# A change to a kernel

A Trainium2 kernel in raw Bass. Each change is traced through the code before it is run; then its result is given, and at the end why.

## The inputs

From the reference program:

~~~python
kernel_name = 'mk_perceiver_d2_seqx_r8_ce5e40'
~~~

The reference program's inputs, by name, type and shape:

~~~text
x: float32 [8, 64, 256]
ctx_2048: float32 [8, 128, 256]
L0_xattn_Wq: float32 [256, 256]
L0_xattn_bq: float32 [256]
L0_xattn_Wkv: float32 [256, 512]
L0_xattn_bkv: float32 [512]
L0_xattn_Wp: float32 [256, 256]
L0_xattn_bp: float32 [256]
L0_attn_Wq: float32 [256, 2048]
L0_attn_Wk: float32 [256, 2048]
L0_attn_Wv: float32 [256, 2048]
L0_attn_Wo: float32 [2048, 256]
L0_attn_lambda_init: float32 [16]
L0_ffn_w_gate: float32 [256, 8]
L0_ffn_w_gate_up: float32 [8, 256, 256]
L0_ffn_w_down: float32 [8, 128, 256]
L0_ffn_w_sh_gate_up: float32 [256, 1024]
L0_ffn_w_sh_down: float32 [512, 256]
L1_xattn_q_w: float32 [256, 2048]
L1_xattn_q_b: float32 [2048]
L1_xattn_k_w: float32 [256, 2048]
L1_xattn_k_b: float32 [2048]
L1_xattn_v_w: float32 [256, 2048]
L1_xattn_v_b: float32 [2048]
L1_xattn_ki_w: float32 [256, 2048]
L1_xattn_ki_b: float32 [2048]
L1_xattn_vi_w: float32 [256, 2048]
L1_xattn_vi_b: float32 [2048]
L1_xattn_o_w: float32 [2048, 256]
L1_xattn_o_b: float32 [256]
L1_xattn_nq_s: float32 [2048]
L1_xattn_nkt_s: float32 [2048]
L1_xattn_nki_s: float32 [2048]
L1_attn_W_latent: float32 [256, 128]
L1_attn_b_latent: float32 [128]
L1_attn_W_d: float32 [256, 2048]
L1_attn_b_d: float32 [2048]
L1_attn_W_proj: float32 [2048, 256]
L1_attn_b_proj: float32 [256]
L1_ffn_Wg: float32 [8, 256]
L1_ffn_w1: float32 [8, 704, 256]
L1_ffn_w3: float32 [8, 704, 256]
L1_ffn_w2: float32 [8, 256, 704]
~~~

## The kernel

This version passes the check below. Parts that the changes do not touch are left out, as marked.

~~~python
from contextlib import ExitStack
import numpy as np
import concourse.bass as bass
from concourse import mybir
ALU = mybir.AluOpType
ACT = mybir.ActivationFunctionType
AX = mybir.AxisListType
F32 = mybir.dt.float32
F32R = mybir.dt.float32r
BF16 = mybir.dt.bfloat16
I16 = mybir.dt.int16
I32 = mybir.dt.int32
U32 = mybir.dt.uint32
P = 128
D = 256
C2 = D // P
B, T = 8, 64
NT = B * T // P
NTOK = B * T
S = 128
NKT = B
# ... lines 22 to 25 left out
E0, E1 = 8, 8
CH0 = 12
CH1 = 11
CHUNKS = 6
# ... lines 30 to 35 stand in the diff
SENT = -3.0e38
WA, WB = 768, 512
L0A = (0, 16, 512, 256)
VG = 4
# ... lines 40 to 53 left out
    def up(self):
        self.n += 1
        return self.base + self.n
def build(nc, x_in, ctx_in, w_x0, w_l0a, w_l0f, w_l1p, w_l1x, w_l1a, w_l1f, gates, vecs, rows, ident_in, mask_in, rope_in, rotm_in, wl_in, out):
    with ExitStack() as top:
        def sem(name):
            return top.enter_context(nc.semaphore(name))
        def sb(name, shape, dt=F32, ctx=top):
            return ctx.enter_context(nc.sbuf_tensor(name, shape, dt))
        ps = top.enter_context(nc.psum_tensor("ps", [P, 8, 512], F32))
        x = sb("x", [P, NT, D])
        xn = sb("xn", [P, NT, D])
# ... lines 66 to 72 left out
        ident = sb("ident", [P, P])
# ... lines 74 to 82 left out
        gate = sb("gate", [P, 2, C2, 8])
# ... lines 84 to 86 left out
        xg = sb("xg", [P, GATHERS, D], ctx=mw)
        xgt = sb("xgt", [P, 2, C2, P], ctx=mw)
        act_g = sb("act_g", [P, 2, WIDE], ctx=mw)
        hx = sb("hx", [P, WIDE], ctx=mw)
        hx_hi = sb("hx_hi", [P, 2, WIDE], F32R, mw)
        hx_lo = sb("hx_lo", [P, 2, WIDE], F32R, mw)
        og = sb("og", [P, 2, D], ctx=mw)
        place_j = sb("place_j", [P, 8, P], F32R, mw)
# ... lines 95 to 100 left out
        ctx = sb("ctx", [P, NKT, D])
        below = sb("below", [P, P], BF16)
        ones_bf = sb("ones_bf", [P, P], BF16)
        before = sb("before", [P, NT, 8], BF16)
        count_j = sb("count_j", [P, P], I32)
# ... lines 106 to 139 left out
        x0 = {n: sem("x0_" + n) for n in (
            "wx_hi", "filled", "mm", "ke", "ve", "dve", "q2", "vr", "vq", "qrep", "kint", "kd", "k1", "kres", "k2", "krep", "idbf", "vti", "vi_t", "vi", "pta",
            "turn", "qkt", "s", "nm", "nb", "e", "pt", "pv", "rs", "out", "y", "at_t", "at_hi", "at_lo")}
# ... lines 143 to 145 left out
        ff = {n: sem("ff_" + n) for n in ("lg", "dve", "shift", "e", "comb", "gates", "g", "sg", "h", "hhi", "hlo", "ev")}
        l1 = {n: sem("l1_" + n) for n in ("set", "sqq", "kst", "qst", "sqk", "acck", "accq", "accp", "ms", "var", "placed", "s", "se", "dve", "sh", "e", "p", "t", "te", "u", "uhi", "ulo", "ohi", "olo")}
        la = {n: sem("la_" + n) for n in ("wl", "tab", "kd", "km", "lt", "lte", "dve", "q", "qm", "qe", "s", "sh", "e", "p", "t", "te", "pv", "ohi", "olo")}
        again = {
# ... lines 150 to 156 stand in the diff
        gather_landed = [sem("gather_landed_%d" % r) for r in range(GATHERS)]
        added = sem("added")
        sums_set, xn_stored, WV = wv_hi, wv_lo, H // VG
        def mo_at(name, n):
            return again[name][1] + n
# ... lines 162 to 176 left out
        def token_halves(pe, n):
            if n is None:
                return [slice(0, NTOK)]
            return first_halves(pe, n)
        def first_halves(pe, n):
            for k in range(2):
                pe.wait_ge(ln_lo, 2 * n + k - 1)
                yield slice(k * NTOK // 2, (k + 1) * NTOK // 2)
        def apart(eng):
            eng.sem_inc(passed, 1)
        def load_block(sp, n, k, m, src, stage, skip=0, first=False):
# ... lines 188 to 198 left out
        def load_first(sp, src, stage, skip=0):
# ... lines 200 to 309 left out
        def ln_dve_split(dve, n, base=0):
            for j in range(2):
                bank, hi, lo = ln_views(j, base)
                dve.wait_ge(ln_hi, 2 * n + j + 1)
                nc.vector.tensor_tensor(lo, bank, hi.bitcast(F32), ALU.subtract).then_inc(ln_lo, 1)
# ... lines 315 to 322 left out
        def busy(pe, bank, count):
            for _ in range(count):
                nc.tensor.matmul(ps[:, bank, :], ident_bf[:], ident_bf[:].unsqueeze(1).broadcast_to([P, 4, P]), start=True, stop=True)
# ... lines 326 to 337 left out
        def ln_act(act, n, base=0):
            for j in range(2):
                bank, hi, _ = ln_views(j, base)
                act.wait_ge(ln_t, 2 * n + j + 1)
                nc.scalar.activation(hi, bank, ACT.Copy).then_inc(ln_hi, 1)
# ... lines 343 to 366 left out
        def flat(ap):
            return ap.rearrange("p a b -> p (a b)")
# ... lines 369 to 378 left out
        pt = sb("pt", [P, RING, B * S], BF16, m0)
# ... lines 380 to 389 left out
        vi = sb("vi", [P, NKT, D], BF16, m0)
        qkt = sb("qkt", [P, 2, NTOK + B * S], BF16, m0)
        ei = flat(kres[:]).bitcast(I16).rearrange("p (r n) -> p r n", r=RING)
        vf = acc[:].rearrange("p (c n) -> p c n", c=C2)
        nm = sb("nm", [P, 3], ctx=m0)
        nb = sb("nb", [P, 3], ctx=m0)
# ... lines 396 to 419 left out
        h_hi = sb("h_hi", [P, 2, 512], F32R, m2)
        h_lo = sb("h_lo", [P, 2, 512], F32R, m2)
# ... lines 422 to 427 left out
        sq = flat(soft[:])
        rk = flat(xn[:, 2:4, :]).rearrange("p (g k) -> p g k", g=4)
# ... lines 430 to 440 left out
        dtl = sb("dtl", [P, NT, P], ctx=m4)
        m4.close()
        mc.close()
# ... lines 444 to 451 stand in the diff
        chosen = sb("chosen", [P, NT, 8], BF16, m5)
        chosen4 = sb("chosen4", [P, NT, 8, 4], BF16, m5)
        shift = sb("shift", [P, NT, 8], ctx=m5)
        over = sb("over", [32, P], BF16, m5)
        slot1 = sb("slot1", [P, NT, 8], ctx=m5)
        own = sb("own", [P, 3, NT], ctx=m5)
        own_i = sb("own_i", [P, 2 * NT], I32, m5)
        own_tile = sb("own_tile", [P, 2 * NT], I32, m5)
        own_row = sb("own_row", [P, 2 * NT], I32, m5)
        in_tile = sb("in_tile", [P, 2 * NT, SLOTS], ctx=m5)
        token_v = sb("token_v", [P, 2 * NT, SLOTS], F32R, m5)
        tile_at = sb("tile_at", [P, SLOTS], ctx=m5)
        begun = sb("begun", [P, SLOTS, 8], ctx=m5)
        begun_sum = sb("begun_sum", [P, SLOTS], ctx=m5)
        expert_of = sb("expert_of", [P, SLOTS], I32, m5)
        gather_idx = sb("gather_idx", [P, SLOTS], U32, m5)
        scatter_idx = sb("scatter_idx", [P, SLOTS], U32, m5)
        unused = sb("unused", [P, SLOTS], ctx=m5)
        second = sb("second", [P, NT, 8], ctx=m5)
        own_w = sb("own_w", [P, 2, NT], ctx=m5)
        own_w_hi = sb("own_w_hi", [P, 2 * NT], F32R, m5)
        own_w_lo = sb("own_w_lo", [P, 2 * NT], F32R, m5)
        weight_v = sb("weight_v", [P, 2 * NT, 2 * SLOTS], F32R, m5)
        slot_w = sb("slot_w", [P, SLOTS], ctx=m5)
# ... lines 476 to 482 stand in the diff
        sums_d = nc.dram_tensor("sums_d", (NTOK + P, D), F32)
        mu = ExitStack()
        ptx = sb("ptx", [P, 2, 4, 2, 2 * T], ctx=mu)
# ... lines 486 to 488 left out
        def setup_sync(sp):
            sp.dma_start(row[:], rows).then_inc(row_loaded, 16)
            sp.dma_start(x[:, 0:2, :], x_in[:, 0:2, :]).then_inc(x_loaded[0], 16)
            sp.dma_start(ident[:], ident_in).then_inc(ident_loaded, 16)
# ... lines 493 to 500 left out
            for dst, src in ((vec, vecs), (mask, mask_in), (rope, rope_in), (gate, gates), (rotm, rotm_in), (wl, wl_in)):
# ... lines 502 to 507 left out
        def setup_pool(pool):
# ... lines 509 to 514 left out
            nc.gpsimd.tensor_tensor(row_lo, row[:, 0:2 * D], row_hi.bitcast(F32), ALU.subtract).then_inc(row_lo_done, 1)
# ... lines 516 to 521 left out
        row_hi, row_lo, row_one = wa_hi[0:1, 0, 0:2 * D], wa_lo[0:1, 0, 0:2 * D], wa_hi[0:1, 1, 0:P]
# ... lines 523 to 527 left out
        def l0x_pe_before(pe):
            def context(h):
                pe.wait_ge(ctx_loaded[h], 16)
                for c in range(C2):
                    for k in range(4):
                        last = nc.tensor.transpose(ps[:, CT_BANK[h] + c, k * P:(k + 1) * P], ctx[:, 4 * h + k, c * P:(c + 1) * P], ident[:])
# ... lines 534 to 593 left out
        def l0x_turn_values(pe, c):
            pe.wait_ge(x0["vti"], 2 * (c + 1))
            pe.wait_ge(x0["qkt"], (3, 6)[c])
            for k in range(NKT):
                last = nc.tensor.transpose(bank_bf(1)[:, k * P:(k + 1) * P], vti[:, c, k * P:(k + 1) * P], ident_bf[:])
            last.then_inc(x0["vi_t"], 1)
# ... lines 600 to 602 left out
        def l0x_turn(pe, pair, part):
            if pair and part:
                pe.wait_ge(x0["qkt"], 2 * pair + part)
            if pair == 1:
                pe.wait_ge(x0["qkt"], 2)
            if (pair, part) in ((1, 1), (3, 0)):
                pe.wait_ge(x0["vi"], pair // 2 + 1)
# ... lines 610 to 613 left out
            last.then_inc(x0["turn"], 1)
# ... lines 615 to 620 left out
        def l0x_pe_unit(pe, n):
            k, a, t, pair, u = n % 8, (n % 8) // 4, n % 4, n // 8, (n // 8) % 2
            if n < UNITS:
                if k == 0 and n:
                    pe.wait_ge(x0["qkt"], 2 * pair + 2)
# ... lines 626 to 629 left out
                for j in range(2):
                    if n == 0:
                        pe.wait_ge(x0["qkt"], j + 1)
# ... lines 633 to 635 left out
            if n >= VL:
# ... lines 637 to 639 left out
                if kp == 0 and q % 4 == 0:
                    pe.wait_ge(x0["vi"], q // 4 + 1)
                if n - VL in ACT_CASTS:
                    pe.wait_ge(x0["pta"], ACT_CASTS.index(n - VL) + 1)
                else:
                    pe.wait_ge(x0["pt"], n - VL + 1 - sum(m < n - VL for m in ACT_CASTS))
# ... lines 646 to 655 left out
        def l0x_out(pe, c, tiles):
            pe.wait_ge(x0["at_lo"], c + 1)
# ... lines 658 to 661 left out
        def l0x_pe(pe):
            l0x_pe_before(pe)
            for n in range(UNITS + VL):
# ... lines 665 to 667 left out
                if n == UNITS:
                    pe.wait_ge(x0["qkt"], H)
# ... lines 670 to 688 left out
        def wx_low(pool, k, n):
            pool.wait_ge(x0["wx_hi"], n)
            cols = slice(k * D, (k + 1) * D)
            nc.gpsimd.tensor_tensor(wx_lo[:, :, cols], wx[:, :, cols], wx_hi[:, :, cols].bitcast(F32), ALU.subtract).then_inc(wx_split, 1)
        def l0x_pool_units(pool):
            def unit(n):
# ... lines 695 to 698 left out
                nc.gpsimd.tensor_copy(pt[:, r, :], pti[:, r, :]).then_inc(x0["pt"], 1)
            def bias(n):
                col, b = 2 * (n // 8) + (n % 4) * H + n % 8 // 4, n % 3
                pool.wait_ge(x0["nm"], n + 1)
                if n >= 3:
                    pool.wait_ge(x0["e"], n - 2)
                nc.gpsimd.tensor_scalar(nb[:, b:b + 1], nm[:, b:b + 1], qs[:, col:col + 1], LN255, ALU.mult, ALU.add).then_inc(x0["nb"], 1)
            def value_ints(c, j):
                pool.wait_ge(x0["vq"], c + 1)
                nc.gpsimd.tensor_tensor(vti[:, c, j * 512:(j + 1) * 512], vf[:, c, j * 512:(j + 1) * 512], rnd[:, :].broadcast_to([P, 512]), ALU.subtract).then_inc(x0["vti"], 1)
            for n in range(UNITS + CAST):
# ... lines 710 to 715 left out
                if n == 5:
                    pool.wait_ge(row_hi_done, 4)
                    nc.gpsimd.tensor_tensor(out_lo, row[:, R_BP:R_BP + D], out_hi.bitcast(F32), ALU.subtract).then_inc(row_lo_done, 1)
# ... lines 719 to 722 left out
        def l0x_sync(sp):
            for n in range(UNITS):
                r = n % RING
                sp.wait_ge(x0["e"], n + 1)
                if n >= RING:
                    sp.wait_ge(x0["pt"], n - RING + 1)
                sp.dma_start_transpose(pti[:, r, :].rearrange("p (k q) -> p k q", q=P), ei[:, r, :]).then_inc(turned_in[r], 16)
        def l0x_act(act):
            act.wait_ge(row_loaded, 16)
            act.wait_ge(set_up, 1)
            nc.scalar.activation(row_one, ones[0:1, :], ACT.Copy).then_inc(row_hi_done, 1)
            nc.scalar.activation(row_hi, row[:, 0:2 * D], ACT.Copy).then_inc(row_hi_done, 1)
            act.wait_ge(wk_loaded, 16)
            nc.scalar.activation(wx_hi[:, :, D:2 * D], wx[:, :, D:2 * D], ACT.Copy).then_inc(x0["wx_hi"], 1)
            def weights_hi(k):
                nc.scalar.activation(wx_hi[:, :, k * D:(k + 1) * D], wx[:, :, k * D:(k + 1) * D], ACT.Copy).then_inc(x0["wx_hi"], 1)
            for h in range(2):
                act.wait_ge(ct_t, h + 1)
                nc.scalar.activation(ct_hi[:, :, 512 * h:512 * (h + 1)], ps[:, CT_BANK[h]:CT_BANK[h] + 2, :], ACT.Copy).then_inc(ct_hi_done, 1)
            act.wait_ge(wx_loaded, 16)
            weights_hi(2)
            for j in range(2):
                bank = ln_views(j, CT_BANK[0])[0]
                act.wait_ge(ln_t, j + 1)
                nc.scalar.activation(xt_full[:, :, 2 * j * P:2 * (j + 1) * P].rearrange("p c (t n) -> p t c n", n=P), bank, ACT.Copy).then_inc(ln_hi, 1)
            weights_hi(3)
            nc.scalar.activation(out_one, ones[0:1, :], ACT.Copy).then_inc(row_hi_done, 1)
            nc.scalar.activation(out_hi, row[:, R_BP:R_BP + D], ACT.Copy).then_inc(row_hi_done, 1)
# ... lines 751 to 755 left out
            def values(c):
                act.wait_ge(x0["mm"], 4 + c)
                nc.scalar.activation(vf[:, c, :], flat(ps[:, V_BANK[c]:V_BANK[c] + 2, :]), ACT.Identity, bias=vec[:, XVB + c:XVB + c + 1]).then_inc(x0["ve"], 1)
            def key_part(r, j):
                ready, src, done = (x0["kd"], kf, x0["k1"]) if r == 0 else (x0["kres"], kres, x0["k2"])
                act.wait_ge(ready, j + 1)
                nc.scalar.activation(slot_of(k_rep, r, 4 * j), head_bits(src, 4 * j), ACT.Copy).then_inc(done, 1)
# ... lines 763 to 768 left out
            for r in range(1, 3):
                nc.scalar.activation(slot_of(q_rep, r, 0), slot_of(q_rep, 0, 0), ACT.Copy).then_inc(x0["qrep"], 1)
            key_part(1, 0)
            key_part(1, 1)
            for part in range(2):
                cols = slice(PART * P * part, min(PART * P * (part + 1), NTOK + B * S))
                act.wait_ge(x0["turn"], part + 1)
# ... lines 776 to 779 left out
            def unit(n):
# ... lines 781 to 787 left out
                nc.scalar.activation(ei[:, n % RING, :], slot(n), ACT.Exp, bias=nb[:, n % 3:n % 3 + 1],
                                     scale=qs[:, col:col + 1], accum_out=sums[:, u, k:k + 1]).then_inc(x0["e"], 1)
# ... lines 790 to 882 left out
                nc.vector.tensor_copy(qkt[:, pair % 2, cols], turn_bank(pair, part)[:, 0:cols.stop - cols.start]).then_inc(x0["qkt"], 1)
# ... lines 884 to 897 left out
                    nc.vector.tensor_reduce(nm[:, n % 3:n % 3 + 1], slot(n), AX.X, ALU.max, negate=True).then_inc(x0["nm"], 1)
# ... lines 899 to 904 left out
                nc.vector.scalar_tensor_tensor(xt_lo[:, c, :], ps[:, 1 + c, :], vs[:, c:c + 1], xt_hi[:, c, :].bitcast(F32), ALU.mult, ALU.subtract).then_inc(x0["at_lo"], 1)
# ... lines 906 to 914 left out
                    nc.vector.tensor_copy(vi[:, :, k * P:(k + 1) * P], bank_bf(1).rearrange("p (k d) -> p k d", d=P)).then_inc(x0["vi"], 1)
# ... lines 916 to 1190 left out
        def ffn_down(m, u, bank, r0, r1, first, final, closing=False):
# ... lines 1192 to 1231 left out
        def l0f_pe(pe):
            ln_pe(pe, 2, 4, idle=(2, 10, 2, 2))
            pe.wait_ge(ff["gates"], 2)
            def down(m, u):
# ... lines 1236 to 1573 left out
        def l1x_dve(dve):
# ... lines 1575 to 1588 left out
                nc.vector.tensor_copy(per_p[:, 0:1], idx_p[:, 0:1]).then_inc(mo["table"], 1)
                dve.wait_ge(mo["table"], mo_at("table", 1))
                nc.vector.tensor_scalar(idx_p[:, 1:2], idx_p[:, 0:1], 3, None, ALU.bitwise_and).then_inc(mo["table"], 1)
                dve.wait_ge(mo["table"], mo_at("table", 2))
                nc.vector.tensor_scalar(per_p[:, 1:2], idx_p[:, 1:2], float(P), 0.5, ALU.mult, ALU.add).then_inc(mo["table"], 1)
                nc.vector.tensor_scalar(per_p[:, 3:4], idx_p[:, 1:2], 0.0, None, ALU.is_equal).then_inc(mo["table"], 1)
                dve.wait_ge(mo["table"], mo_at("table", 4))
                nc.vector.tensor_tensor(per_p[:, 1:2], per_p[:, 1:2], per_p[:, 3:4], ALU.subtract).then_inc(mo["table"], 1)
                nc.vector.tensor_scalar(per_p[:, 2:3], per_p[:, 0:1], float(NTOK + 1), None, ALU.add).then_inc(mo["table"], 1)
                nc.vector.tensor_scalar(per_p[:, 4:5], per_p[:, 0:1], float(P // 2), None, ALU.is_ge).then_inc(mo["table"], 1)
                nc.vector.tensor_scalar(per_p[:, 5:6], per_p[:, 0:1], float(P // 2), None, ALU.is_lt).then_inc(mo["table"], 1)
                nc.vector.tensor_scalar(below[:], count_j[:], per_p[:, 0:1], None, ALU.is_ge).then_inc(mo["table"], 1)
                nc.vector.tensor_scalar(before[:], count_j[:, 0:32].rearrange("p (e k) -> p e k", k=4)[:, :, 0].unsqueeze(1).broadcast_to([P, NT, 8]), per_p[:, 0:1], float(P), ALU.is_gt, ALU.mult).then_inc(mo["table"], 1)
# ... lines 1602 to 1634 left out
            def scaled(m, u):
                nc.vector.tensor_tensor(mx[:, 4 * u:4 * u + 4], mx[:, 4 * u:4 * u + 4], rms[:, NKT:NKT + NT], ALU.mult).then_inc(l1["sh"], 1)
            def weights(m, u):
# ... lines 1638 to 1642 left out
            def mixed(pair, c):
                dve.wait_ge(l1["uhi"], 2 * pair + c + 1)
                nc.vector.tensor_tensor(by_pair(u_lo, c), mixed_in_bank(), by_pair(u_hi, c).bitcast(F32), ALU.subtract).then_inc(l1["ulo"], 1)
            def outs(h, u):
                dve.wait_ge(l1["ohi"], h + 1)
                nc.vector.scalar_tensor_tensor(ot_lo[:, u, 0, :], ps[:, VALUE_BANK[u], :], vec[:, bass.ds(h + VB, 1)], ot_hi[:, u, 0, :].bitcast(F32), ALU.add, ALU.subtract).then_inc(l1["olo"], 1)
# ... lines 1649 to 1679 left out
            nc.vector.tensor_tensor(rk, rk, rms[:, NKT:NKT + NT].unsqueeze(2).broadcast_to([P, NT, S]), ALU.mult).then_inc(l1["placed"], 1)
            dve.wait_ge(l1["placed"], 2)
# ... lines 1682 to 1807 left out
        def l1a_act(act):
# ... lines 1809 to 1813 left out
            def table(k, n):
# ... lines 1815 to 1822 left out
            nc.scalar.activation(parts[:], ps[:, 2, 2 * T:2 * T + H + 2], ACT.Copy).then_inc(la["tab"], 1)
# ... lines 1824 to 1827 left out
            nc.scalar.activation(lat[:].rearrange("p t d -> p (t d)"), ps[:, 3, :], ACT.Copy).then_inc(la["lte"], 1)
            def turned(j):
                act.wait_ge(la["t"], j + 1)
                nc.scalar.activation(flat(dtl[:]), ps[:, 2, :], ACT.Copy).then_inc(la["te"], 1)
# ... lines 1832 to 1860 left out
        def l1a_dve(dve):
# ... lines 1862 to 1864 left out
            def keys():
# ... lines 1866 to 1870 left out
                nc.vector.tensor_tensor(flat(krot[:]), flat(krot[:]), flat(kodd[:]), ALU.add).then_inc(la["km"], 1)
# ... lines 1872 to 1874 left out
            def rotated(j):
                dve.wait_ge(la["qm"], 2 * j + 2)
                nc.vector.tensor_tensor(flat(qrot[:]), flat(qrot[:]), flat(qodd[:]), ALU.add).then_inc(la["qe"], 1)
            def outs(j, u):
                dve.wait_ge(la["ohi"], j + 1)
                for a in range(2):
                    last = nc.vector.tensor_tensor(by_batch(ot_lo[:, u, a, :]), banks45f(a),
                                                   by_batch(ot_hi[:, u, a, :]).bitcast(F32), ALU.subtract)
                last.then_inc(la["olo"], 1)
            def shifted(j):
                c = Count(count_of(j))
                dve.wait_ge(la["s"], j + 1)
                if j not in MASK_PE:
                    nc.vector.tensor_tensor(groups(st), groups(ps[:, 3, :]), mask[:].unsqueeze(1).broadcast_to([P, 8, T]), ALU.add).then_inc(la["dve"], 1)
                    dve.wait_ge(la["dve"], c.up())
                nc.vector.tensor_reduce(mx[:], groups(masked_of(j)), AX.X, ALU.max, negate=True).then_inc(la["dve"], 1)
                dve.wait_ge(la["dve"], c.up())
                nc.vector.tensor_scalar(mx[:], mx[:], HD ** -0.5, None, ALU.mult).then_inc(la["sh"], 1)
            def weights(j, u):
# ... lines 1894 to 1902 left out
            for j in range(STEPS):
# ... lines 1904 to 1909 left out
                weights(j, j % 2)
# ... lines 1911 to 1916 left out
        def slot_of_tile(m):
            return (m - 1) % RAWS
        def tiles_sync(sp):
            def load_tile(r, slot, first):
                sp.dma_start(tw[:, slot, :, :], w_l1f[bass.ds(first, CHUNKS)].rearrange("k p m -> p k m")).then_inc(tile_loaded[r], 16)
# ... lines 1922 to 1926 left out
            for k in range(2):
                sp.wait_ge(ln_xn, 2 * 5 + k + 1)
                sp.dma_start(xn_d[k * 2 * P:(k + 1) * 2 * P].rearrange("(t p) d -> p t d", p=P), xn[:, 2 * k:2 * k + 2, :]).then_inc(xn_stored, 16)
            sp.wait_ge(mo["expert"], mo_at("expert", 1))
            for m in range(1, TILES):
                r = m % RAWS
                e = sp.value_load(expert_of[0:1, m:m + 1], min_val=0, max_val=E1 - 1)
                if m >= RAWS:
                    sp.wait_ge(mo["up"], mo_at("up", m - RAWS + 1))
                    sp.wait_ge(mo["dw_lo"], mo_at("dw_lo", m - RAWS + 1))
                pair = e // 2
# ... lines 1938 to 1944 stand in the diff
                sp.dma_start(out[:, 2 * k:2 * k + 2, :], x[:, 2 * k:2 * k + 2, :]).then_inc(stored, 16)
            sp.wait_ge(stored, 32)
        def up_banks(m):
            return 3 * (m % 2)
        def up_gate(m, g):
            return flat(ps[:, up_banks(m):up_banks(m) + 3, :])[:, g * WIDE:(g + 1) * WIDE]
        def l1f_pe(pe):
            ln_pe(pe, 5, 4, idle=(2, 10, 2, 2))
            for k in range(2):
                pe.wait_ge(ln_hi, 2 * 5 + k + 1)
                for t in half(k):
                    for c in range(C2):
                        last = nc.tensor.matmul(ps[:, 6, 8 * t:8 * t + 8], xt_full[:, c, t * P:(t + 1) * P], gate[:, 1, c, :], start=c == 0, stop=c == 1)
            last.then_inc(mo["logits"], 1)
            busy(pe, 2, 8)
            pe.wait_ge(mo["chosen"], mo_at("chosen", 1))
            pe.wait_ge(mo["table"], mo_at("table", 10))
            ranks = ps[:, 7, 0:8 * NT].rearrange("p (t e) -> p t e", t=NT)
            nc.tensor.matmul(ranks, below[:], chosen[:], start=True, stop=False, skip_group_check=True)
            for t in range(1, NT):
                nc.tensor.matmul(ranks[:, t:NT, :], ones_bf[:], chosen[:, 0:NT - t, :], start=False, stop=False, skip_group_check=True)
            pe.wait_ge(mo["chosen"], mo_at("chosen", 2))
            for t in range(NT):
                last = nc.tensor.matmul(ps[0:32, 6, 0:P], chosen4[:, t, :, :].rearrange("p e k -> p (e k)"), ones_bf[:], start=t == 0, stop=t == NT - 1)
            last.then_inc(mo["counts"], 1)
            pe.wait_ge(mo["over"], mo_at("over", 1))
# ... lines 1971 to 1993 stand in the diff
                pe.wait_ge(mo["x_copied"], mo_at("x_copied", m + 1))
                pe.wait_ge(tile_loaded[r], TURNED + 16 * (m // RAWS + 1))
                if m >= 2:
                    pe.wait_ge(mo["h"], mo_at("h", m - 1))
                for g in range(2):
# ... lines 1999 to 2004 stand in the diff
                pe.wait_ge(mo["dw_lo"], mo_at("dw_lo", m + 1))
                pe.wait_ge(mo["h_lo"], mo_at("h_lo", m + 1))
                if m:
                    pe.wait_ge(mo["scaled"], mo_at("scaled", m))
                for k in range(CHUNKS):
# ... lines 2010 to 2034 stand in the diff
                pool.wait_ge(mo["scaled"], mo_at("scaled", m + 1))
                if m:
                    pool.wait_ge(added, 16 * m)
                else:
                    pool.wait_ge(sums_set, WV + 32)
                nc.gpsimd.indirect_dma_start(sums_d[:, :], bass.IndirectOffsetOnAxis(scatter_idx[:, m:m + 1], 0), og[:, m % 2, :], None, compute_op=ALU.add).then_inc(added, 16)
# ... lines 2041 to 2050 stand in the diff
                    gather(m + 3)
        def l1f_act(act):
            def x_copy(m):
# ... lines 2054 to 2064 stand in the diff
                nc.scalar.activation(act_g[:, m % 2, P:WIDE - P], up_gate(m, 0)[:, P:WIDE - P], ACT.Silu).then_inc(mo["gate"], 1)
            def h_high(m):
                act.wait_ge(mo["h"], mo_at("h", m + 1))
                if m >= 2:
                    act.wait_ge(mo["down"], mo_at("down", m - 1))
                nc.scalar.activation(hx_hi[:, m % 2, :], hx[:], ACT.Copy).then_inc(mo["h_hi"], 1)
            def down_high(m):
                r, u = m % RAWS, m % 2
                act.wait_ge(tile_loaded[r], TURNED + 16 * (m // RAWS + 1))
                if m >= 2:
                    act.wait_ge(mo["down"], mo_at("down", m - 1))
                nc.scalar.activation(dw_hi[:, u, :, :], tw[:, slot_of_tile(m), :, 4 * P:6 * P], ACT.Copy).then_inc(mo["dw_hi"], 1)
            load_table(act, ACT.Silu)
            down_high(0)
            for j in range(2):
                act.wait_ge(ln_t, 2 * 5 + j + 1)
                nc.scalar.activation(xt_full[:, :, 2 * j * P:2 * (j + 1) * P].rearrange("p c (t n) -> p t c n", n=P), ln_views(j, 4)[0], ACT.Copy).then_inc(ln_hi, 1)
            act.wait_ge(mo["shift"], mo_at("shift", 1))
            nc.scalar.activation(shift[:], shift[:], ACT.Tanh).then_inc(mo["tanh"], 1)
            x_copy(0)
            act.wait_ge(mo["masks"], mo_at("masks", 2))
            for m in range(TILES):
# ... lines 2087 to 2095 stand in the diff
            nc.vector.memset(logit[:, :, 8:16], SENT)
            dve.wait_ge(mo["table"], mo_at("table", 10))
            nc.vector.tensor_scalar(tile_at[:], count_j[:, 0:SLOTS], float(P), None, ALU.mult).then_inc(mo["table"], 1)
            ln_dve_norm(dve, 5)
# ... lines 2100 to 2106 left out
            nc.vector.tensor_tensor(shift[:], best[:, :, 0:1].broadcast_to([P, NT, 8]), best[:, :, 1:2].broadcast_to([P, NT, 8]), ALU.add).then_inc(step, 1)
# ... lines 2108 to 2116 left out
            nc.vector.tensor_copy(chosen4[:].rearrange("p t e k -> p (t e) k"), chosen[:].rearrange("p t e -> p (t e)").unsqueeze(2).broadcast_to([P, NT * 8, 4])).then_inc(mo["chosen"], 1)
# ... lines 2118 to 2120 left out
            dve.wait_ge(mo["ranks"], mo_at("ranks", 1))
            nc.vector.tensor_tensor(slot1[:], ps[:, 7, 0:8 * NT].rearrange("p (t e) -> p t e", t=NT), chosen[:], ALU.mult).then_inc(step, 1)
            dve.wait_ge(step, c.up())
            nc.vector.tensor_reduce(own[:, 1, :], slot1[:], AX.X, ALU.max).then_inc(step, 1)
            nc.vector.tensor_reduce(own[:, 2, :], slot1[:], AX.X, ALU.add).then_inc(step, 1)
            c.up()
            dve.wait_ge(step, c.up())
            nc.vector.tensor_tensor(own[:, 0, :], own[:, 2, :], own[:, 1, :], ALU.subtract).then_inc(step, 1)
# ... lines 2129 to 2134 stand in the diff
            dve.wait_ge(step, c.up())
            def places(k):
                cols = slice(4 * k, 4 * k + 4)
                nc.vector.tensor_tensor(place_j[:, cols, :], count_j[:].unsqueeze(1).broadcast_to([P, 4, P]), own_row[:, cols].unsqueeze(2).broadcast_to([P, 4, P]), ALU.is_equal).then_inc(mo["place"], 1)
            places(0)
            nc.vector.tensor_tensor(in_tile[:], count_j[:, 0:SLOTS].unsqueeze(1).broadcast_to([P, 8, SLOTS]), own_tile[:].unsqueeze(2).broadcast_to([P, 8, SLOTS]), ALU.is_equal).then_inc(step, 1)
# ... lines 2141 to 2153 stand in the diff
            dve.wait_ge(step, c.up())
            nc.vector.scalar_tensor_tensor(scatter_idx[:], unused[:], -1.0, ps[:, 6, 0:SLOTS], ALU.add, ALU.add).then_inc(mo["scatter_at"], 1)
            dve.wait_ge(mo["tanh"], mo_at("tanh", 1))
            nc.vector.tensor_scalar(shift[:], shift[:], 1.0, 0.5, ALU.add, ALU.mult).then_inc(step, 1)
            dve.wait_ge(step, c.up())
            nc.vector.tensor_tensor(shift[:], shift[:], chosen[:], ALU.mult).then_inc(step, 1)
            nc.vector.tensor_tensor(second[:], slot1[:], own[:, 1, :].unsqueeze(2).broadcast_to([P, NT, 8]), ALU.is_equal).then_inc(step, 1)
# ... lines 2161 to 2164 left out
            nc.vector.tensor_reduce(own_w[:, 1, :], second[:], AX.X, ALU.add).then_inc(step, 1)
            nc.vector.tensor_tensor(shift[:], shift[:], second[:], ALU.subtract).then_inc(step, 1)
            c.up()
            dve.wait_ge(step, c.up())
            nc.vector.tensor_reduce(own_w[:, 0, :], shift[:], AX.X, ALU.add).then_inc(step, 1)
            dve.wait_ge(step, c.up())
            nc.vector.tensor_copy(own_w_hi[:], flat(own_w[:])).then_inc(step, 1)
            dve.wait_ge(step, c.up())
            nc.vector.tensor_tensor(own_w_lo[:], flat(own_w[:]), own_w_hi[:].bitcast(F32), ALU.subtract).then_inc(step, 1)
            dve.wait_ge(step, c.up())
            for part, cols in ((own_w_hi, slice(0, SLOTS)), (own_w_lo, slice(SLOTS, 2 * SLOTS))):
                last = nc.vector.tensor_tensor(weight_v[:, :, cols], in_tile[:], part[:].bitcast(F32).unsqueeze(2).broadcast_to([P, 8, SLOTS]), ALU.mult)
            last.then_inc(mo["weight_v"], 1)
            def product(m):
# ... lines 2179 to 2195 stand in the diff
            def down_low(m):
                r, u = m % RAWS, m % 2
                dve.wait_ge(mo["dw_hi"], mo_at("dw_hi", m + 1))
                nc.vector.tensor_tensor(dw_lo[:, u, :, :], tw[:, slot_of_tile(m), :, 4 * P:6 * P], dw_hi[:, u, :, :].bitcast(F32), ALU.subtract).then_inc(mo["dw_lo"], 1)
            dve.wait_ge(mo["expert"], mo_at("expert", 1))
            nc.vector.tensor_scalar(odd_of[:], expert_of[:], 1, None, ALU.bitwise_and).then_inc(step, 1)
            dve.wait_ge(step, c.up())
            for k in range(2):
# ... lines 2204 to 2228 stand in the diff
        def _(sp):
            setup_sync(sp)
            for src, stage in zip((w_l0a, w_l0f, w_l1p, w_l1x, w_l1a), (L0A, L0F, L1P, L1X, L1A)):
                if stage is L0A:
# ... lines 2233 to 2282 left out
def kernel(**inputs):
# ... lines 2284 to 2312 left out
    cols = [g[k].reshape(H, P).T for k in ("L1_xattn_q_b", "L1_xattn_ki_b", "L1_xattn_vi_b", "L1_xattn_nq_s", "L1_xattn_nki_s", "L1_attn_b_d")]
# ... lines 2314 to 2316 left out
    ident = _np.eye(P, dtype=_np.float32)
# ... lines 2318 to 2340 left out
~~~

## The check

Each version is built for the chip and then run in the instruction-level simulator with its race detector on. The run must end, and the outputs must be finite and agree with the reference within bounds. A version can fail by a data race, a semaphore race, a deadlock, NaN or inf, wrong values, a read of memory that it has not written, or a refusal by the build. The simulator fills memory that was never written with NaN and refuses most reads of bytes that still belong to an earlier tile. The race detector takes semaphore waits and drains, with what follows from them, as order. Queue order serves between TensorE's matmuls and transposes, except in the row-tile case below; on another engine it does not order a compute instruction's write after an earlier compute instruction's read, whatever the distance. It also counts as data races, when nothing orders them, two engines on one PSUM bank and 32-partition quadrant, reads included; two matmuls from different row tiles of one tiling mode into one bank and quadrant; and two Pool instructions in which different Q7 cores both read or both write the same 16 partitions, the cores being counted from each operand's start partition. A wait on an engine's compute instruction covers its earlier compute instructions. Most reads of SBUF or PSUM bytes last written under another tensor's name are refused, padding included.

## Change 1, to the kernel above

~~~diff
--- before.py
+++ after.py
@@ -30,6 +30,7 @@
 WIDE = CHUNKS * P
 TILES, SLOTS, RAWS, GATHERS = 15, 16, 4, 4
 LAST = TILES - 1
+PLACED = TILES - 2
 ROUND = 12582912.0
 LN255 = float(np.log(255.0))
 RING = 4
@@ -150,7 +151,7 @@
             "logits": ("wx_hi", 3), "chosen": ("filled", 2), "counts": ("mm", 5), "over": ("ke", 2), "ranks": ("ve", 2), "token_v": ("dve", 13), "place": ("q2", 1),
             "tokens": ("vr", 2), "weight_v": ("vq", 2), "weights": ("qrep", 3), "dve": ("kint", 2), "shift": ("kd", 2), "tanh": ("k1", 2), "expert": ("kres", 2),
             "gather_at": ("k2", 2), "scatter_at": ("krep", 2), "x_t": ("idbf", 3), "x_copied": ("vti", 4),
-            "masks": ("turn", 16), "last_at": ("qkt", 16), "placed": ("at_lo", 2), "total": ("y", 1), "h_hi": ("vi", 2), "h_lo": ("vi_t", 2), "dw_hi": ("pta", 2), "dw_lo": ("out", 8), "up": ("s", 64), "gate": ("nm", 64), "h": ("nb", 64),
+            "masks": ("turn", 16), "first_at": ("e", 64), "row_hi": ("pt", 62), "last_at": ("qkt", 16), "placed": ("at_lo", 2), "total": ("y", 1), "h_hi": ("vi", 2), "h_lo": ("vi_t", 2), "dw_hi": ("pta", 2), "dw_lo": ("out", 8), "up": ("s", 64), "gate": ("nm", 64), "h": ("nb", 64),
             "down": ("pv", 64), "scaled": ("rs", 8), "count": ("at_t", 2), "table": ("at_hi", 2)}
         mo = {n: x0[first] for n, (first, _) in again.items()}
         tile_loaded, TURNED = turned_in, 16 * H * NT // RING
@@ -444,8 +445,11 @@
         m5 = ExitStack()
         odd_of = sb("odd_of", [P, SLOTS], I32, m5)
         masks = sb("masks", [P, 2, SLOTS], ctx=m5)
-        last_id = sb("last_id", [P, 1], ctx=m5)
-        last_at = sb("last_at", [P, NT, P], ctx=m5)
+        first_at = sb("first_at", [P, NT, P], ctx=m5)
+        last_id = sb("last_id", [P, 2], ctx=m5)
+        last_at = sb("last_at", [P, 2, NT, P], F32R, m5)
+        og_hi = sb("og_hi", [P, 2, D], F32R, m5)
+        og_lo = sb("og_lo", [P, 2, D], F32R, m5)
         logit = sb("logit", [P, NT, 16], ctx=m5)
         best = sb("best", [P, NT, 8], ctx=m5)
         marked = sb("marked", [P, NT, 16], ctx=m5)
@@ -476,7 +480,7 @@
         slot_w_lo = sb("slot_w_lo", [P, SLOTS], ctx=m5)
         dw_hi = sb("dw_hi", [P, 2, CHUNKS, D], F32R, m5)
         dw_lo = sb("dw_lo", [P, 2, CHUNKS, D], F32R, m5)
-        sb("spare_up", [P, 4384], ctx=m5)
+        sb("spare_up", [P, 2304], ctx=m5)
         tw = sb("tw", [P, RAWS, CHUNKS, 6 * P], ctx=m5)
         m5.close()
         xn_d = nc.dram_tensor("xn_d", (NTOK, D), F32)
@@ -1938,7 +1942,7 @@
                 odd = nc.s_assert_within(e - 2 * pair, 0, 1, skip_runtime_bounds_check_because="the lowest bit of e")
                 first = nc.s_assert_within(pair * CH1 + odd * (CHUNKS - 1), 0, 4 * CH1 - CHUNKS, skip_runtime_bounds_check_because="four pairs of CH1 chunks")
                 load_tile(r, slot_of_tile(m), first)
-            sp.wait_ge(added, 16 * LAST)
+            sp.wait_ge(added, 16 * PLACED)
             sp.dma_start(x[:], sums_d[0:NTOK].rearrange("(t p) d -> p t d", p=P)).then_inc(xn_stored, 16)
             for k in range(2):
                 sp.wait_ge(mo["total"], mo_at("total", k + 1))
@@ -1971,23 +1975,28 @@
             nc.tensor.matmul(ranks, over[:], before[0:32], start=False, stop=True, skip_group_check=True).then_inc(mo["ranks"], 1)
             nc.tensor.matmul(ps[:, 5, 0:8], over[:], before[0:32, 0, :], start=True, stop=True).then_inc(mo["ranks"], 1)
             busy(pe, 2, 8)
+            pe.wait_ge(mo["first_at"], mo_at("first_at", 1))
+            for c in range(C2):
+                for t in range(NT):
+                    last = nc.tensor.matmul(ps[:, 4, c * P:(c + 1) * P], xn[:, t, c * P:(c + 1) * P], first_at[:, t, :], start=t == 0, stop=t == NT - 1)
+            last.then_inc(mo["x_t"], 1)
             pe.wait_ge(mo["token_v"], mo_at("token_v", 1))
             for k in range(2):
                 pe.wait_ge(mo["place"], mo_at("place", k + 1))
                 for j in range(4 * k, 4 * k + 4):
                     last = nc.tensor.matmul(ps[:, 6, 0:SLOTS], place_j[:, j, :], token_v[:, j, :], start=j == 0, stop=j == 7)
             last.then_inc(mo["tokens"], 1)
-            busy(pe, 2, 12)
-            pe.wait_ge(mo["weight_v"], mo_at("weight_v", 1))
-            for j in range(8):
-                last = nc.tensor.matmul(ps[:, 7, 0:2 * SLOTS], place_j[:, j, :], weight_v[:, j, :], start=j == 0, stop=j == 7)
-            last.then_inc(mo["weights"], 1)
+            def slot_weights():
+                pe.wait_ge(mo["weight_v"], mo_at("weight_v", 1))
+                for j in range(8):
+                    last = nc.tensor.matmul(ps[:, 7, 0:2 * SLOTS], place_j[:, j, :], weight_v[:, j, :], start=j == 0, stop=j == 7)
+                last.then_inc(mo["weights"], 1)
             def gathered(m):
-                pe.wait_ge(gather_landed[m % GATHERS], 16 * (m // GATHERS + 1))
-                if m:
-                    pe.wait_ge(mo["x_copied"], mo_at("x_copied", m))
+                r = (m - 1) % GATHERS
+                pe.wait_ge(gather_landed[r], 16 * ((m - 1) // GATHERS + 1))
+                pe.wait_ge(mo["x_copied"], mo_at("x_copied", m))
                 for c in range(C2):
-                    last = nc.tensor.transpose(ps[:, 6, c * P:(c + 1) * P], xg[:, m % GATHERS, c * P:(c + 1) * P], ident[:])
+                    last = nc.tensor.transpose(ps[:, 6, c * P:(c + 1) * P], xg[:, r, c * P:(c + 1) * P], ident[:])
                 last.then_inc(mo["x_t"], 1)
             def up(m):
                 u, r = m % 2, m % RAWS
@@ -1999,6 +2008,8 @@
                     for k in range(CHUNKS):
                         for c in range(C2):
                             last = nc.tensor.matmul(up_gate(m, g)[:, k * P:(k + 1) * P], tw[:, slot_of_tile(m), k, (2 * g + c) * P:(2 * g + c + 1) * P], xgt[:, u, c, :], start=c == 0, stop=c == 1)
+                        if m == LAST and g == 1 and k == 1:
+                            last.then_inc(mo["up"], 1)
                 last.then_inc(mo["up"], 1)
             def down(m):
                 u = m % 2
@@ -2010,25 +2021,41 @@
                     cols = slice(k * P, (k + 1) * P)
                     last = mm3(ps[:, 7, 0:D], (hx_hi[:, u, cols], hx_lo[:, u, cols]), (dw_hi[:, u, k, :], dw_lo[:, u, k, :]), k == 0, k == CHUNKS - 1)
                 last.then_inc(mo["down"], 1)
-            gathered(0)
-            busy(pe, 2, 2)
+            busy(pe, 2, 1)
             for m in range(TILES + 1):
                 if m < TILES:
                     up(m)
+                if m == 0:
+                    slot_weights()
                 if m + 1 < TILES:
                     gathered(m + 1)
-                if m:
+                if m and m < TILES:
                     down(m - 1)
-            pe.wait_ge(mo["last_at"], mo_at("last_at", NT))
-            pe.wait_ge(mo["scaled"], mo_at("scaled", TILES))
+            down_last(pe)
+            rows_placed(pe, PLACED)
+            rows_placed(pe, LAST)
+        def down_last(pe):
+            for k in range(CHUNKS):
+                if k % 3 == 0:
+                    pe.wait_ge(mo["h"], mo_at("h", TILES + k // 3))
+                last = nc.tensor.matmul(ps[:, 6, 0:D], hx[:, k * P:(k + 1) * P], tw[:, slot_of_tile(LAST), k, 4 * P:6 * P], start=k == 0, stop=k == CHUNKS - 1)
+            last.then_inc(mo["down"], 1)
+        def rows_placed(pe, m):
+            i = m - PLACED
+            if i == 0:
+                pe.wait_ge(mo["last_at"], mo_at("last_at", 2 * NT))
+            pe.wait_ge(mo["scaled"], mo_at("scaled", m + 1))
             for t in range(NT):
-                nc.tensor.matmul(last_rows(t // 2)[:, t % 2, :], last_at[:, t, :], og[:, LAST % 2, :], start=True, stop=True).then_inc(mo["placed"], 1)
+                nc.tensor.matmul(last_rows(t // 2)[:, t % 2, :], last_at[:, i, t, :], og_hi[:, i, :], start=i == 0 and t % 2 == 0, stop=False, skip_group_check=True)
+                last = nc.tensor.matmul(last_rows(t // 2)[:, t % 2, :], last_at[:, i, t, :], og_lo[:, i, :], start=False, stop=i == 1 and t % 2 == 1, skip_group_check=True)
+                if i == 1 and t % 2 == 1:
+                    last.then_inc(mo["placed"], 1)
         def last_rows(k):
             return ps[:, up_banks(LAST - 1) + k, :].rearrange("p (t d) -> p t d", t=2)
         def l1f_pool(pool):
             def gather(m):
-                r = m % GATHERS
-                if m >= GATHERS:
+                r = (m - 1) % GATHERS
+                if m > GATHERS:
                     pool.wait_ge(mo["x_t"], mo_at("x_t", m - GATHERS + 1))
                 nc.gpsimd.indirect_dma_start(xg[:, r, :], None, xn_d[:, :], bass.IndirectOffsetOnAxis(gather_idx[:, m:m + 1], 0)).then_inc(gather_landed[r], 16)
             def scatter(m):
@@ -2041,10 +2068,10 @@
             ln_pool(pool, 5)
             pool.wait_ge(mo["gather_at"], mo_at("gather_at", 1))
             pool.wait_ge(xn_stored, WV + 32)
-            for m in range(3):
+            for m in range(1, 3):
                 gather(m)
             pool.wait_ge(mo["scatter_at"], mo_at("scatter_at", 1))
-            for m in range(LAST + 2):
+            for m in range(PLACED + 2):
                 if m >= 2:
                     scatter(m - 2)
                 if m + 3 < TILES:
@@ -2054,11 +2081,17 @@
                 act.wait_ge(mo["x_t"], mo_at("x_t", m + 1))
                 if m >= 2:
                     act.wait_ge(mo["up"], mo_at("up", m - 1))
-                nc.scalar.activation(flat(xgt[:, m % 2, :, :]), ps[:, 6, 0:D], ACT.Copy).then_inc(mo["x_copied"], 1)
+                nc.scalar.activation(flat(xgt[:, m % 2, :, :]), ps[:, 6 if m else 4, 0:D], ACT.Copy).then_inc(mo["x_copied"], 1)
             def gate_of(m):
                 act.wait_ge(mo["up"], mo_at("up", m + 1))
                 if m >= 2:
                     act.wait_ge(mo["h"], mo_at("h", m - 1))
+                if m == LAST:
+                    nc.scalar.activation(act_g[:, m % 2, 0:P], up_gate(m, 0)[:, 0:P], ACT.Silu, scale=masks[:, 0, m:m + 1])
+                    nc.scalar.activation(act_g[:, m % 2, P:3 * P], up_gate(m, 0)[:, P:3 * P], ACT.Silu).then_inc(mo["gate"], 1)
+                    nc.scalar.activation(act_g[:, m % 2, 3 * P:WIDE - P], up_gate(m, 0)[:, 3 * P:WIDE - P], ACT.Silu)
+                    nc.scalar.activation(act_g[:, m % 2, WIDE - P:WIDE], up_gate(m, 0)[:, WIDE - P:WIDE], ACT.Silu, scale=masks[:, 1, m:m + 1]).then_inc(mo["gate"], 1)
+                    return
                 ends = slice(0, P), slice(WIDE - P, WIDE)
                 for k in range(2):
                     nc.scalar.activation(act_g[:, m % 2, ends[k]], up_gate(m, 0)[:, ends[k]], ACT.Silu, scale=masks[:, k, m:m + 1])
@@ -2087,9 +2120,13 @@
                 gate_of(m)
                 if m + 1 < TILES:
                     x_copy(m + 1)
-                h_high(m)
-                if m + 1 < TILES:
+                if m < LAST:
+                    h_high(m)
+                if m + 1 < LAST:
                     down_high(m + 1)
+            for m in (PLACED, LAST):
+                act.wait_ge(mo["down"], mo_at("down", m + 1))
+                nc.scalar.activation(og_hi[:, m - PLACED, :], ps[:, 7 if m < LAST else 6, 0:D], ACT.Copy, scale=slot_w[:, m:m + 1]).then_inc(mo["row_hi"], 1)
         def l1f_dve(dve):
             c = Count(mo_at("dve", 0))
             step = mo["dve"]
@@ -2129,6 +2166,14 @@
             dve.wait_ge(step, c.up())
             nc.vector.tensor_scalar(own_i[:], flat(own[:, 0:2, :]), -1.0, None, ALU.add).then_inc(step, 1)
             dve.wait_ge(step, c.up())
+            nc.vector.tensor_tensor(first_at[:], count_j[:].unsqueeze(1).broadcast_to([P, NT, P]), own_i[:, 0:NT].unsqueeze(2).broadcast_to([P, NT, P]), ALU.is_equal).then_inc(mo["first_at"], 1)
+            dve.wait_ge(mo["ranks"], mo_at("ranks", 2))
+            dve.wait_ge(mo["table"], mo_at("table", 11))
+            nc.vector.tensor_tensor(begun[:], ps[:, 5, 0:8].unsqueeze(1).broadcast_to([P, SLOTS, 8]), tile_at[:].unsqueeze(2).broadcast_to([P, SLOTS, 8]), ALU.is_le).then_inc(step, 1)
+            dve.wait_ge(step, c.up())
+            nc.vector.tensor_reduce(begun_sum[:], begun[:], AX.X, ALU.add).then_inc(step, 1)
+            dve.wait_ge(step, c.up())
+            nc.vector.tensor_scalar(expert_of[:], begun_sum[:], -1.0, None, ALU.add).then_inc(mo["expert"], 1)
             nc.vector.tensor_scalar(own_tile[:], own_i[:], 7, None, ALU.arith_shift_right).then_inc(step, 1)
             nc.vector.tensor_scalar(own_row[:], own_i[:], P - 1, None, ALU.bitwise_and).then_inc(step, 1)
             c.up()
@@ -2141,13 +2186,6 @@
             dve.wait_ge(step, c.up())
             nc.vector.tensor_tensor(token_v[:], in_tile[:], token1[:].rearrange("p k t -> p (k t)").unsqueeze(2).broadcast_to([P, 8, SLOTS]), ALU.mult).then_inc(mo["token_v"], 1)
             places(1)
-            dve.wait_ge(mo["ranks"], mo_at("ranks", 2))
-            dve.wait_ge(mo["table"], mo_at("table", 11))
-            nc.vector.tensor_tensor(begun[:], ps[:, 5, 0:8].unsqueeze(1).broadcast_to([P, SLOTS, 8]), tile_at[:].unsqueeze(2).broadcast_to([P, SLOTS, 8]), ALU.is_le).then_inc(step, 1)
-            dve.wait_ge(step, c.up())
-            nc.vector.tensor_reduce(begun_sum[:], begun[:], AX.X, ALU.add).then_inc(step, 1)
-            dve.wait_ge(step, c.up())
-            nc.vector.tensor_scalar(expert_of[:], begun_sum[:], -1.0, None, ALU.add).then_inc(mo["expert"], 1)
             dve.wait_ge(mo["tokens"], mo_at("tokens", 1))
             nc.vector.tensor_scalar(gather_idx[:], ps[:, 6, 0:SLOTS], -1.0, 0.0, ALU.add, ALU.max).then_inc(mo["gather_at"], 1)
             nc.vector.tensor_scalar(unused[:], ps[:, 6, 0:SLOTS], 0.0, per_p[:, 2:3], ALU.is_equal, ALU.mult).then_inc(step, 1)
@@ -2179,17 +2217,23 @@
                 dve.wait_ge(mo["gate"], mo_at("gate", m + 1))
                 if m:
                     dve.wait_ge(mo["h_lo"], mo_at("h_lo", m))
+                if m == LAST:
+                    dve.wait_ge(mo["up"], mo_at("up", TILES + 1))
+                    for k in range(2):
+                        cols = slice(3 * P * k, 3 * P * (k + 1))
+                        dve.wait_ge(mo["gate"], mo_at("gate", TILES + k))
+                        nc.vector.tensor_tensor(hx[:, cols], act_g[:, m % 2, cols], up_gate(m, 1)[:, cols], ALU.mult).then_inc(mo["h"], 1)
+                    return
                 nc.vector.tensor_tensor(hx[:], act_g[:, m % 2, :], up_gate(m, 1), ALU.mult).then_inc(mo["h"], 1)
             def scaled(m):
                 dve.wait_ge(mo["down"], mo_at("down", m + 1))
+                if m >= PLACED:
+                    dve.wait_ge(mo["row_hi"], mo_at("row_hi", m - PLACED + 1))
+                    nc.vector.scalar_tensor_tensor(og_lo[:, m - PLACED, :], ps[:, 7 if m < LAST else 6, 0:D], slot_w[:, m:m + 1], og_hi[:, m - PLACED, :].bitcast(F32), ALU.mult, ALU.subtract).then_inc(mo["scaled"], 1)
+                    return
                 if m >= 2:
                     dve.wait_ge(added, 16 * (m - 1))
                 nc.vector.tensor_scalar(og[:, m % 2, :], ps[:, 7, 0:D], slot_w[:, m:m + 1], None, ALU.mult).then_inc(mo["scaled"], 1)
-            dve.wait_ge(mo["weights"], mo_at("weights", 1))
-            nc.vector.tensor_copy(slot_w_lo[:], ps[:, 7, SLOTS:2 * SLOTS]).then_inc(step, 1)
-            dve.wait_ge(step, c.up())
-            nc.vector.tensor_tensor(slot_w[:], ps[:, 7, 0:SLOTS], slot_w_lo[:], ALU.add).then_inc(step, 1)
-            dve.wait_ge(step, c.up())
             def h_low(m):
                 dve.wait_ge(mo["h_hi"], mo_at("h_hi", m + 1))
                 nc.vector.tensor_tensor(hx_lo[:, m % 2, :], hx[:], hx_hi[:, m % 2, :].bitcast(F32), ALU.subtract).then_inc(mo["h_lo"], 1)
@@ -2204,25 +2248,34 @@
                 nc.vector.tensor_scalar(masks[:, k, :], odd_of[:], float(k), per_p[:, 4 + k:5 + k], ALU.is_equal, ALU.max).then_inc(mo["masks"], 1)
             def last_places():
                 dve.wait_ge(mo["scatter_at"], mo_at("scatter_at", 1))
-                nc.vector.tensor_copy(last_id[:], scatter_idx[:, LAST:TILES]).then_inc(step, 1)
+                nc.vector.tensor_copy(last_id[:], scatter_idx[:, PLACED:TILES]).then_inc(step, 1)
                 dve.wait_ge(step, c.up())
-                for t in range(NT):
-                    nc.vector.tensor_scalar(last_at[:, t, :], count_j[:], float(t * P), last_id[:, 0:1], ALU.add, ALU.is_equal).then_inc(mo["last_at"], 1)
+                for i in range(2):
+                    for t in range(NT):
+                        nc.vector.tensor_scalar(last_at[:, i, t, :], count_j[:], float(t * P), last_id[:, i:i + 1], ALU.add, ALU.is_equal).then_inc(mo["last_at"], 1)
+            def slot_weights():
+                dve.wait_ge(mo["weights"], mo_at("weights", 1))
+                nc.vector.tensor_copy(slot_w_lo[:], ps[:, 7, SLOTS:2 * SLOTS]).then_inc(step, 1)
+                dve.wait_ge(step, c.up())
+                nc.vector.tensor_tensor(slot_w[:], ps[:, 7, 0:SLOTS], slot_w_lo[:], ALU.add).then_inc(step, 1)
+                dve.wait_ge(step, c.up())
             down_low(0)
             for m in range(TILES + 1):
                 if m < TILES:
                     product(m)
+                if m == 0:
+                    slot_weights()
                 if m:
                     scaled(m - 1)
-                if m < TILES:
+                if m < LAST:
                     h_low(m)
-                if m + 1 < TILES:
+                if m + 1 < LAST:
                     down_low(m + 1)
                 if m == 0:
                     last_places()
             dve.wait_ge(xn_stored, WV + 48)
             for k in range(2):
-                dve.wait_ge(mo["placed"], mo_at("placed", 2 * k + 2))
+                dve.wait_ge(mo["placed"], mo_at("placed", k + 1))
                 nc.vector.tensor_tensor(x[:, 2 * k:2 * k + 2, :], x[:, 2 * k:2 * k + 2, :], last_rows(k), ALU.add).then_inc(mo["total"], 1)
         block = top.enter_context(nc.Block())
         @block.sync
~~~

### Trace

1. The hunks in the diff's order.
- Constants: `PLACED = TILES - 2` = 13, with `LAST` = 14.
- Semaphores: `first_at` on `x0["e"]` after 64, `row_hi` on `x0["pt"]` after 62.
- SBUF: adds `first_at`, `og_hi`, `og_lo`; doubles `last_at` (now F32R) and `last_id`; cuts `spare_up` to 2304.
- SP: the final load waits `16 * PLACED`.
- PE: tile 0's transposed rows come from `xn` times `first_at` in bank 4. `slot_weights` moves after `up(0)`, gather slots shift to `(m - 1) % GATHERS`, `up` gains an early increment for tile 14, `down_last` uses bank 6, and `rows_placed` runs for tiles 13 and 14.
- Pool: gathers start at 1 and scatters end at tile 12.
- ACT: tile 0 is copied from bank 4, `gate_of(14)` is split into four activations, and `row_hi` activations are added.
- DVE: `first_at` is written, the `begun` block moves up, `product(14)` is in two halves, `scaled` has a branch for 13 and 14, and `slot_weights` moves.

2. Semaphore bases. Do 64 and 62 match the earlier use? `x0["e"]` gets one increment for each of the units, and `nm`, `nb` and `pv` already use 64. `x0["pt"]` misses the units in `ACT_CASTS`, which `pta` counts as 2, so 64 - 2 = 62. No other entry of `again` names `e` or `pt`. Closed.

3. Space. `first_at` adds 2048 bytes per partition, `last_at` 2048, `og_hi` 2048, `og_lo` 2048 and `last_id` 4, about 8196. `spare_up` gives up 2080 * 4 = 8320. The total shrinks slightly. The new addresses lie over earlier stages whose lines are left out, so nothing is concluded about them.

4. Tile 0 without a gather. `own[:, 0, :]` is sum minus max, the lower of a token's two slots, and `own_i` is that minus 1. Tile 0 belongs to expert 0, which can only be a token's lower choice, so comparing `own_i[:, 0:NT]` with 0..127 selects the right rows. The product has `xn[:, t, c * P:(c + 1) * P]` stationary, and gives [feature, slot], as the transpose did. Bank 4 then takes two groups one after the other; the second `start` clears bits only after the first group has finished. Unused slots become zeros, finite. `up(1)` next writes banks 3 to 5 and waits for `x_copied` 2, past ACT's bank 4 read. Closed.

5. Bank 6 and bank 7 reuse. Could `gathered(1)` write bank 6 while DVE still reads it for `scatter_idx`? `slot_weights()` stands before `gathered(1)` and waits `weight_v`, which DVE increments after `scatter_idx`. Could `down(0)` overwrite the weights in bank 7? It waits `h_lo` 1, and DVE issues `h_low(0)` after `slot_weights`, which ends with a wait on its reads. Both close.

6. Counts of the gather. `gather(1)` to `gather(4)` fill slots 0 to 3. `gather(5)` goes to slot 0 and waits `x_t` 2, which `gathered(1)` gives after the first increment from `first_at`. `gathered(5)` waits for 16 * 2 on that slot. The last, `gather(14)`, goes to slot 1 and waits `x_t` 11, the increment of `gathered(10)`. Pool's trips 2 to 14 scatter tiles 0 to 12, 13 * 16 = 208 on `added`, as SP asks. No deadlock appears.

7. DVE's step counter. The moved `begun` block keeps two increments and two `c.up()` calls. `slot_weights` has two and two. `first_at` uses its own semaphore. `ranks` 2 is incremented before PE waits for `first_at`, so there is no cycle.

8. `up(14)`. `up_banks(14)` = 0, so the flat view is columns 0 to 1535 over banks 0, 1 and 2. Gate 0 is 0 to 767: bank 0, and bank 1 up to 767. Gate 1 is 768 to 1535: chunks 0 and 1 fill the rest of bank 1, chunks 2 to 5 fill bank 2. The early `up` increment (15) follows chunk 1, so ACT reads banks 0 and 1 while PE writes only bank 2. That closes PE against ACT.

9. `gate_of(14)` against `product(14)`. ACT's first two activations read 0 to 383, and the second increments `gate` to 15, since tiles 0 to 13 gave 14. The third reads `up_gate(m, 0)[:, 3 * P:WIDE - P]`, columns 384 to 639, in banks 0 and 1. The fourth reads 640 to 767, in bank 1, and increments `gate` to 16.
DVE waits `gate` 15, `h_lo` 14, `up` 16, then for k = 0 `mo_at("gate", TILES + k)` = 15 once more. It then reads `up_gate(m, 1)[:, 0:384]`, columns 768 to 1151, banks 1 and 2.
So DVE's first half reads bank 1 with ACT covered only through its second activation, while the third and fourth also read bank 1 in all partitions.

10. Does another wait order these reads? `up` 16 comes from PE's last matmul, which waits on nothing that ACT does after its second activation. `h_lo` 14 is DVE's own increment from tile 13. ACT in turn waits on nothing of DVE's between its second and fourth activations; its next wait is `down` for the row copies. No chain exists in either direction. The four matmul chunks still to run after `up` 15 may often delay DVE past ACT in time, but that is timing rather than a semaphore. The Trainium skill's page on PSUM states that ScalarE and VectorE reads of one bank and quadrant collide even at disjoint columns. The check counts reads too, so this is a race.

11. The second half. For k = 1 DVE waits `gate` 16 and reads 1152 to 1535 in bank 2 only, clean. `down_last` waits `h` 15 and then 16, and writes bank 6, whose last reader was `x_copy(14)`, covered by `up(14)`'s wait on `x_copied` 15. Closed.

12. Row placement. ACT reads bank 7 for tile 13 after `down` 14, and DVE reads it only after `row_hi` 1, so that pair is ordered; tile 14 in bank 6 likewise. `rows_placed` writes banks 3 and 4, whose `up(13)` data ACT and DVE have consumed before `h` 15. `start` at t even for tile 13 clears a bank once, the odd t finds clear bits and overwrites, and tile 14 then adds. `placed` gets two increments, matching `k + 1`. All operands are F32R in pairs. Closed.

13. Weighing. Indexing, counts, tile 0 and the final accumulation hold up. The one fault is step 9: ACT's third and fourth activations and DVE's first product half read PSUM bank 1 with no semaphore between them, on every schedule. The forecast is a data race reported on that bank, with values otherwise right.

Verdict before the run: it fails with a data race (chance of passing: 8 in 100).

### Result

The version failed with a data race.

~~~text
PsumBankConflict: PSUM bank conflict (core 0): DVE READ(ps) and the earlier Activation READ(ps) both use PSUM bank 1, partitions 0-31, and nothing orders them: the earlier instruction is Activation instruction #695 and engine DVE is only synchronized with Activation instructions through #693.
Prior Instruction I-3339 : ACT Activation out=[dt.float32@act_g_set+640:[[1536, 128], [1, 128]]] in=[dt.float32@ps_set+640:[[4096, 128], [1, 128]], 0, dt.float32@masks_set+30:[[32, 128], [1, 1]], 0] func=ActivationFunctionType.Silu  update:S[x0_nm]++1
Current Instruction I-5087 : DVE TensorTensor wait:S[x0_nm]>=79 out=[dt.float32@hx_set:[[768, 128], [1, 384]]] in=[dt.float32@act_g_set:[[1536, 128], [1, 384]], dt.float32@ps_set+768:[[4096, 128], [1, 384]]] op=AluOpType.mult  update:S[x0_nb]++1
~~~

## Trying a fix

Step 9 found this: Activation #695 (`ps_set+640`) against DVE's I-5087 (`ps_set+768`), both bank 1. `x0_nm` at 79 is `gate` 15, covering ACT only through #693. The half must await `gate` 16; waiting in `product` leaves both halves and their `h` increments intact.

~~~diff
--- before.py
+++ after.py
@@ -2222,5 +2222,5 @@
                     for k in range(2):
                         cols = slice(3 * P * k, 3 * P * (k + 1))
-                        dve.wait_ge(mo["gate"], mo_at("gate", TILES + k))
+                        dve.wait_ge(mo["gate"], mo_at("gate", TILES + 1))
                         nc.vector.tensor_tensor(hx[:, cols], act_g[:, m % 2, cols], up_gate(m, 1)[:, cols], ALU.mult).then_inc(mo["h"], 1)
                     return
~~~

`gate` 16 is carried by ACT's fourth activation, so it covers the third as well, and DVE's bank 1 read follows both. ACT reaches that increment after `up` 15 and needs nothing from `product(14)`, so no cycle arises. No count or space changes. `down_last` still starts its first three chunks on `h` 15. The remaining risk is a later fault in the row placement that this stop hid; the printed waits show none. Chance of passing: 90 in 100.

The patched version passed the check.

The run confirms that waiting for `gate` 16 before `product(14)`'s first half removes the conflict and that no later fault stops the check; the patched version was not run on a chip. It cures the fault, since of the two product halves only the first reads bank 1, and it now follows all of ACT's reads there. It gives up the overlap of ACT's third and fourth activations with DVE's first half, and the early `gate` 15 releases no product any more.

## Why change 1 failed

The deciding rule, in the message and the Trainium skill's PSUM page alike, covers two engines on one bank and quadrant, reads included. Before the change, `gate` rose once a tile, on ACT's last read of it, and `product` waited for that.

On a chip, overlapping reads raise `PSUM_COLLISION` and mostly return wrong data; whether they overlap on a given run is timing, not run.

The trace in hindsight. Step 9 decided it, with step 10 ruling out `up` 16 and `h_lo` 14 as an order.

Step 9 named the third and fourth activations; the message names the fourth. The pass of the patched version, which keeps these parts, settles for the check the tile 0 product, the bank 6 and 7 reuse, the gather counts and the row placement (steps 4 to 7 and 12). Step 3 left the overlay of the new buffers on earlier stages to lines left out; the pass settles that for the check too. Step 10's remark on matmul delay is timing and was not run.

To carry over. When work on PSUM is split so that two engines overlap on its parts, map each part's columns to banks of 512 fp32 columns, and check that every access, read or write, issued after the early increment either shares no bank and 32-partition quadrant with what that increment releases on the other engine, or is ordered against it by another wait.
